# A change to a kernel

A Trainium2 kernel in Tile. Each change is traced through the code before it is run; then its result is given, and at the end why.

## The inputs

From the reference program:

~~~python
kernel_name = 'mk_prb_d2_jaxref_r4_28a8d3'
~~~

The reference program's inputs, by name, type and shape:

~~~text
L0_attn_hidden_states: float32 [4, 512, 512]
L0_attn_position_ids: int32 [4, 512]
L0_attn_q_w: float32 [512, 512]
L0_attn_k_w: float32 [512, 512]
L0_attn_v_w: float32 [512, 512]
L0_attn_o_w: float32 [512, 512]
L0_attn_W1: float32 [32, 16, 16]
L0_attn_b1: float32 [32, 1, 16]
L0_attn_ttt_norm_weight: float32 [32, 16]
L0_attn_ttt_norm_bias: float32 [32, 16]
L0_attn_ttt_lr_weight: float32 [32, 1, 512]
L0_attn_ttt_lr_bias: float32 [32, 1]
L0_attn_learnable_token_idx: float32 [16]
L0_attn_post_norm_weight: float32 [512]
L0_attn_post_norm_bias: float32 [512]
L0_ffn_gate_w: float32 [1408, 512]
L0_ffn_up_w: float32 [1408, 512]
L0_ffn_down_w: float32 [512, 1408]
L0_ffn_gate_s: float32 [1408]
L0_ffn_up_s: float32 [1408]
L0_ffn_down_s: float32 [512]
L1_attn_W_DKV: float32 [512, 128]
L1_attn_b_DKV: float32 [128]
L1_attn_W_UK: float32 [128, 2048]
L1_attn_b_UK: float32 [2048]
L1_attn_W_UV: float32 [128, 2048]
L1_attn_b_UV: float32 [2048]
L1_attn_W_DQ: float32 [512, 384]
L1_attn_b_DQ: float32 [384]
L1_attn_W_UQ: float32 [384, 2048]
L1_attn_b_UQ: float32 [2048]
L1_attn_W_QR: float32 [128, 64]
L1_attn_W_KR: float32 [128, 64]
L1_attn_W_O: float32 [2048, 512]
L1_attn_b_O: float32 [512]
L1_ffn_gate_up_proj: float32 [4, 512, 1024]
L1_ffn_down_proj: float32 [4, 512, 512]
~~~

## The kernel

This version passes the check below. Parts that the changes do not touch are left out, as marked.

~~~python
# ... lines 1 to 5 stand in the diff
from concourse import mybir
from concourse.masks import make_identity
from concourse._compat import with_exitstack
F32 = mybir.dt.float32
AF = mybir.ActivationFunctionType
ALU = mybir.AluOpType
AX = mybir.AxisListType
PSUM = bass.MemoryType.PSUM
P = 128
B, L, HS = 4, 512, 512
NT = B * L
NC = HS // P
NH, HD, K = 32, 16, 16
NM = L // K
NG = 16
W2 = NG * HD
CH = 4
CT = CH * K
NCHUNK = NM // CH
# ... lines 25 to 30 stand in the diff
NI = INTER // P
H, D, KVC, QC, RD = 16, 128, 128, 384, 64
HALF = RD // 2
THETA = 10000.0
NHG = 4
HPG = H // NHG
KQ = P - HALF
E, EI = 4, 512
@with_exitstack
def trunk_kernel(ctx: ExitStack, tc: tile.TileContext, a: dict, out: bass.AP):
    nc = tc.nc
    const = ctx.enter_context(tc.tile_pool(name="const", bufs=1))
    def load(pool, name, shape, src=None, eng=None):
# ... lines 44 to 82 stand in the diff
        ps_pj = px.enter_context(tc.tile_pool(name="b_pspj", bufs=2, space=PSUM))
        ps_ff = px.enter_context(tc.tile_pool(name="b_psff", bufs=2, space=PSUM))
        ps_dn = px.enter_context(tc.tile_pool(name="b_psdn", bufs=1, space=PSUM))
        ps_st = px.enter_context(tc.tile_pool(name="b_psst", bufs=1, space=PSUM))
        quarters = [slice(32 * q, 32 * q + 32) for q in range(4)]
        def mm(out, lhsT, rhs, start=True, stop=True):
# ... lines 89 to 230 stand in the diff
            tcols = slice(u * P, (u + 1) * P)
            def split(ap):
                return ap.rearrange("p (be al h d) -> p be al h d", be=NC, al=4, h=2)
            pk = psum()
            for be in range(NC):
                nc.tensor.transpose(pk[:, be * P : (be + 1) * P], k1[ch][:, be, tcols], ident)
            for h in range(2):
# ... lines 238 to 243 stand in the diff
            for h in range(2):
                nc.vector.tensor_add(
                    view[:, :, h, 64:128].rearrange("p be (al d) -> p be al d", d=HD),
# ... lines 247 to 252 stand in the diff
                    pl,
                    xTs[ch][:, c, tcols],
                    lrw[:, c, :].rearrange("p (al r) -> p r al", r=32)[:, :NS, :],
                    c == 0,
                    c == NC - 1,
                )
            nc.vector.tensor_add(t[:, :, 128:RW], pl, lrb_s)
            nc.scalar.activation(t[:, :, 128:RW], t[:, :, 128:RW], AF.Sigmoid)
            for b2 in range(2):
                for i in range(CH):
                    p0 = b2 * CT + i * K
# ... lines 264 to 269 stand in the diff
            ch, i = divmod(n, CH)
            kv = wk.tile([P, B, RW], F32, tag="kv", name=f"kv_{n}", bufs=3)
            nc.sync.dma_start(out=kv, in_=rows_d[ch][i].rearrange("s t b x -> (s t) b x"))
            def at(t, r):
                return t[r].rearrange("p be (b t) -> p b be t", b=B)[:, :, :, i * K : (i + 1) * K]
            sk = wk.tile([P, B, NC, 2, K], F32, tag="sk", name=f"sk_{n}")
            for h in range(2):
                nc.gpsimd.tensor_scalar_mul(sk[:, :, :, h, :], at(k1[ch], slice(0, P)), m2[:, h : h + 1])
            for al, r in enumerate(quarters):
                nc.gpsimd.tensor_copy(
                    wq_bd[r, :, al, HD:].rearrange("p (b be) t -> p b be t", b=B), at(q1[ch], r)
                )
            km = wk.tile([P, B, 4, 2, HD], F32, tag="km", name=f"km_{n}")
            for h in range(2):
                nc.gpsimd.tensor_scalar_mul(
# ... lines 285 to 289 left out
        def weights_out(n):
# ... lines 291 to 293 left out
            wh = wk.tile([P, NG, 2, HD], F32, tag="wh", name=f"wh_{n}")
# ... lines 295 to 297 left out
        def first_product(n, pre):
            pz = ps_st.tile([P, NG, 2 * HD], F32, tag="pz", name=f"pz_{n}")
# ... lines 300 to 310 left out
        def gradient(n, pz, pre):
# ... lines 312 to 327 left out
            def by_batch(ap):
                return ap.rearrange("p (b al) d -> p b (al d)", b=B)
# ... lines 330 to 343 left out
            nc.vector.scalar_tensor_tensor(u, xh, -1.0 / HD, u, ALU.mult, ALU.add)
            g = wk.tile([P, NG, HD], F32, tag="grad", name=f"grad_{n}")
            nc.vector.tensor_mul(g, u, spread(rl.rearrange("p b al -> p (b al)")))
            return g
        def update(n, g, pre):
            for be, r in enumerate(quarters):
                (nc.vector.tensor_copy if be < 2 else nc.scalar.copy)(g_bd[r, :, be, :], g[r])
            for b in range(B):
                for al, r in enumerate(quarters):
                    mm(
                        wacc[r, b].rearrange("p be d -> p (be d)"),
                        pre["km"][:, 4 * b + al, :],
                        g_bd[:, 4 * b + al].rearrange("p be d -> p (be d)"),
                        False,
                        True,
# ... lines 359 to 367 stand in the diff
            for be, r in enumerate(quarters):
                nc.vector.scalar_tensor_tensor(
                    a_bd[r, :, be, :K],
                    pz[r, :, HD:],
                    1.0,
                    mneg[r].unsqueeze(1).to_broadcast([32, NG, K]),
# ... lines 374 to 384 stand in the diff
                        a_bd[:, 4 * b + al],
                        False,
# ... lines 387 to 393 stand in the diff
            if i == CH - 1:
# ... lines 395 to 403 stand in the diff
                hid[ch] = wk.tile([P, NI, CW], F32, tag="hid", name=f"hid_{ch}", bufs=1)
            pf = ps_ff.tile([P, 2, CW], F32, tag="pf", name=f"pf_{ch}_{i}")
            for j, nm in enumerate(("wg", "wu")):
                w = wk.tile([P, NC, P], F32, tag=nm, name=f"{nm}_{ch}_{i}")
                nc.sync.dma_start(out=w, in_=a[nm][i])
                for c in range(NC):
                    mm(pf[:, j, :], w[:, c, :], xTs[ch][:, c, :], c == 0, c == NC - 1)
            sg = wk.tile([P, CW], F32, tag="sg", name=f"sg_{ch}_{i}")
            nc.scalar.activation(sg, pf[:, 0, :], AF.Silu, scale=gs[:, i : i + 1])
# ... lines 413 to 452 stand in the diff
                half = zb[:, 2 * j : 2 * j + 2].rearrange("p c t -> p (c t)")
                pv = psum()
                mm(pv, ones16, sq[:, 2 * j : 2 * j + 2].rearrange("p c t -> p (c t)"))
                rs = wk.tile([P, 512], F32, tag="pn_rs", name=f"pn_rs_{ch}_{j}", bufs=1)
                nc.scalar.activation(rs, pv, AF.Sqrt, bias=eps_ttt, scale=1.0)
                nc.vector.reciprocal(rs, rs)
                nc.vector.tensor_mul(half, half, rs)
            for be in range(NC):
                nc.scalar.activation(
# ... lines 462 to 472 stand in the diff
                for be in range(NC):
                    mm(pt[:, u : u + 1], sq[:, be, u * P : (u + 1) * P], onesd[:, :1], be == 0, be == NC - 1)
            nc.scalar.activation(rt, pt[:, :2], AF.Sqrt, bias=eps_ttt, scale=1.0)
            nc.vector.reciprocal(rt, rt)
            for u in range(2):
                po = psum()
                for be in range(NC):
                    mm(po, zb[:, be, u * P : (u + 1) * P], wo[:, be, :], be == 0, be == NC - 1)
                t = yf.pop((ch, u))
                nc.vector.scalar_tensor_tensor(t, po, rt[:, u : u + 1], t, ALU.mult, ALU.add)
                for b2 in range(2):
# ... lines 484 to 591 stand in the diff
                    nc.tensor.matmul(
                        po,
                        lhsT=inter[:, i, b * P : (b + 1) * P],
                        rhs=dn[:, i, :],
                        start=(i == 0),
                        stop=(i == EI // P - 1),
                    )
                nc.vector.tensor_add(y[b][:, e, :], po, y[b][:, e, :])
                nc.gpsimd.tensor_add(y[b][:, e, :], y[b][:, e, :], bo)
    with ExitStack() as px:
        one = px.enter_context(tc.tile_pool(name="e_one", bufs=1))
        wk = px.enter_context(tc.tile_pool(name="e_wk", bufs=2))
        ps_pj = px.enter_context(tc.tile_pool(name="e_pspj", bufs=3, space=PSUM))
        ps_sc = px.enter_context(tc.tile_pool(name="e_pssc", bufs=3, space=PSUM))
        ps_tr = px.enter_context(tc.tile_pool(name="e_pstr", bufs=2, space=PSUM))
        scale = 1.0 / math.sqrt(D)
# ... lines 608 to 613 left out
        def head_bias(name, wr):
            bias = load(one, name, [P, H])
            pb = ps_pj.tile([P, L], F32, tag="pj", name=f"pb_{name}")
# ... lines 617 to 623 left out
        for b in range(B):
            pt = ps_tr.tile([P, E, P], F32, tag="tr", name=f"lv_tr_{b}")
# ... lines 626 to 628 left out
        def turned(w, nm):
            pt = ps_tr.tile([P, HPG, P], F32, tag="tr", name=f"ptw_{nm}")
# ... lines 631 to 635 left out
        def group_weights(hg):
# ... lines 637 to 650 left out
            ow = wk.tile([P, HPG, HS], F32, tag="ow", name=f"ow_{hg}", bufs=1)
# ... lines 652 to 673 left out
        def queries_keys(hg, b, h, w):
            nm = f"{hg}_{b}_{h}"
# ... lines 676 to 691 left out
        def softmax(qT, kT, nm):
            pr = wk.tile([P, E, L], F32, tag="pr", name=f"prob_{nm}")
            for i in range(E):
                ps = ps_sc.tile([P, L], F32, tag="sc", name=f"sc_{nm}_{i}")
# ... lines 696 to 703 left out
        def context(pr, b, ctxT, h, nm):
            prT = wk.tile([P, E, L], F32, tag="prT", name=f"prT_{nm}")
            for i in range(E):
                pt = ps_tr.tile([P, E, P], F32, tag="tr", name=f"tr_{nm}_{i}")
# ... lines 708 to 716 left out
        def project_out(hg, b, w, ctxT):
            for e in range(E):
                po = ps_pj.tile([P, HS], F32, tag="pj", name=f"po_{hg}_{b}_{e}")
# ... lines 720 to 731 left out
        ws, cs, qk, probs = {}, {}, {}, {}
        ws[0] = group_weights(0)
        for i in range(len(units) + 2):
            if i < len(units):
                hg, b, h = units[i]
# ... lines 737 to 761 left out
        "tinv": np.tile((np.float32(1.0) / (i + 1).astype(np.float32))[None], (P, 1)),
# ... lines 763 to 767 left out
    hg, bp, h2 = np.meshgrid(np.arange(4), np.arange(2), np.arange(2), indexing="ij")
    head = hg.reshape(-1)[None, :] * 8 + q[:, None] * 2 + h2.reshape(-1)[None, :]
    w1 = inp["L0_attn_W1"][head, r16[:, None]].reshape(P, W2)
    b1 = inp["L0_attn_b1"][head, 0].reshape(P, W2)
    gamma = inp["L0_attn_ttt_norm_weight"][head].reshape(P, W2)
    beta = inp["L0_attn_ttt_norm_bias"][head].reshape(P, W2)
# ... lines 774 to 776 left out
    cols = (np.arange(H)[:, None] * D + perm[None, :]).reshape(-1)
# ... lines 778 to 834 left out
~~~

## The check

Each version is built for the chip and then run in the instruction-level simulator with its race detector on. The run must end, and the outputs must be finite and agree with the reference within bounds. A version can fail by a data race, a semaphore race, a deadlock, NaN or inf, wrong values, a read of memory that it has not written, or a refusal by the build. The simulator fills memory that was never written with NaN and refuses most reads of bytes that still belong to an earlier tile. Tile gives a tile its slot at its first write; tiles of one tag take their slots in the order in which the code first writes them, while other ready work may be reordered; a deadlock over slots is found when the kernel is built.

## Change 1, to the kernel above

~~~diff
--- before.py
+++ after.py
@@ -1,5 +1,6 @@
 import math
 from contextlib import ExitStack
+from itertools import chain
 import numpy as np
 import concourse.bass as bass
 import concourse.tile as tile
@@ -25,6 +26,8 @@
 CW = B * CT
 NS = 8
 RW = 2 * 64 + 4
+START = 17.0
+STEP_A, STEP_B, STEP_C = 11.0, 4.0, 8.0
 TTT_EPS = 1e-6
 LN_EPS = 1e-5
 INTER = 1408
@@ -44,39 +47,20 @@
         t = pool.tile(shape, F32, tag=name, name=name)
         (eng or nc.sync).dma_start(out=t, in_=a[name] if src is None else src)
         return t
-    def bcast_row(pool, name, n, src=None):
-        t = pool.tile([P, n], F32, tag=name, name=name)
-        row = a[name] if src is None else src
-        nc.gpsimd.dma_start(out=t, in_=row.unsqueeze(0).to_broadcast([P, n]))
-        return t
     ident = const.tile([P, P], F32, tag="ident", name="ident")
     make_identity(nc, ident)
     eps_ln = const.tile([P, 1], F32, tag="eps_ln", name="eps_ln")
     nc.vector.memset(eps_ln, LN_EPS)
     dram = ctx.enter_context(tc.tile_pool(name="dram", bufs=1, space=bass.MemoryType.DRAM))
     yd = dram.tile([B, L, HS], F32, tag="yd", name="yd")
+    xe_d = dram.tile([2 * NCHUNK, P, NC, E, 32], F32, tag="xe_d", name="xe_d")
+    bo = const.tile([P, HS], F32, tag="bo", name="bo")
+    wdkv = load(const, "W_DKV", [P, NC, KVC], a["W_DKV"].rearrange("(c p) o -> p c o", p=P), nc.gpsimd)
+    wdq = load(const, "W_DQ", [P, NC, QC], a["W_DQ"].rearrange("(c p) o -> p c o", p=P), nc.gpsimd)
     eps_ttt = const.tile([P, 1], F32, tag="eps_ttt", name="eps_ttt")
     nc.vector.memset(eps_ttt, TTT_EPS)
     def rows_of(ap, b):
         return ap[b].rearrange("(j e) d -> j e d", e=E)
-    def layernorm_T(src, wk, psp, b, put):
-        st = wk.tile([P, E, 6], F32, tag="ln_st", name=f"ln_st{b}")
-        mv = wk.tile([P, E, 2], F32, tag="ln_mv", name=f"ln_mv{b}")
-        for e in range(E):
-            nc.vector.bn_stats(out=st[:, e, :], in_=src[:, e, :])
-            nc.vector.bn_aggr(out=mv[:, e, :], in_=st[:, e, :])
-        rs = wk.tile([P, E], F32, tag="ln_rs", name=f"ln_rs{b}")
-        nc.scalar.activation(rs, mv[:, :, 1], AF.Sqrt, bias=eps_ln, scale=1.0)
-        nc.vector.reciprocal(rs, rs)
-        for e in range(E):
-            xn = wk.tile([P, HS], F32, tag="ln_xn", name=f"ln_xn{b}_{e}")
-            nc.vector.tensor_scalar(
-                xn, src[:, e, :], mv[:, e, 0:1], rs[:, e : e + 1], ALU.subtract, ALU.mult
-            )
-            pt = psp.tile([P, NC, P], F32, tag="ln_pt", name=f"ln_pt{b}_{e}")
-            for c in range(NC):
-                nc.tensor.transpose(pt[:, c, :], xn[:, c * P : (c + 1) * P], ident)
-            put(e, pt)
     with ExitStack() as px:
         one = px.enter_context(tc.tile_pool(name="b_one", bufs=1))
         wk = px.enter_context(tc.tile_pool(name="b_wk", bufs=2))
@@ -89,142 +73,108 @@
             nc.tensor.matmul(out, lhsT=lhsT, rhs=rhs, start=start, stop=stop, skip_group_check=True)
         def psum():
             return ps_pj.tile([P, 512], F32, tag="pj", name="pj")
-        def norm(ch):
-            xT = wk.tile([P, NC, CW], F32, tag="xT", name=f"xT{ch}", bufs=3)
-            for u in range(2):
-                xt = wk.tile([P, HS], F32, tag="xt", name=f"xt{ch}_{u}")
-                load_rows(xt, a["x"], ch, u)
-                st = wk.tile([P, 6], F32, tag="ln_st", name=f"ln_st{ch}_{u}")
-                mv = wk.tile([P, 2], F32, tag="ln_mv", name=f"ln_mv{ch}_{u}")
-                nc.vector.bn_stats(out=st, in_=xt)
-                nc.vector.bn_aggr(out=mv, in_=st)
-                rs = wk.tile([P, 1], F32, tag="ln_rs", name=f"ln_rs{ch}_{u}")
-                nc.scalar.activation(rs, mv[:, 1:2], AF.Sqrt, bias=eps_ln, scale=1.0)
-                nc.vector.reciprocal(rs, rs)
-                nc.vector.tensor_scalar(xt, xt, mv[:, 0:1], rs, ALU.subtract, ALU.mult)
-                pt = psum().rearrange("p (c t) -> p c t", c=NC)
-                for c in range(NC):
-                    nc.tensor.transpose(pt[:, c, :], xt[:, c * P : (c + 1) * P], ident)
-                nc.scalar.copy(xT[:, :, u * P : (u + 1) * P], pt)
-            return xT
+        xTs, xns = {}, {}
         def load_rows(t, src, ch, u):
             for b2 in range(2):
                 nc.sync.dma_start(
                     out=t[b2 * CT : (b2 + 1) * CT, :], in_=src[2 * u + b2, ch * CT : (ch + 1) * CT, :]
                 )
-        xTs = {0: norm(0)}
+        def row_norm(dst, src, nm):
+            st = wk.tile([P, 6], F32, tag="ln_st", name=f"ln_st{nm}")
+            mv = wk.tile([P, 2], F32, tag="ln_mv", name=f"ln_mv{nm}")
+            nc.vector.bn_stats(out=st, in_=src)
+            nc.vector.bn_aggr(out=mv, in_=st)
+            rs = wk.tile([P, 1], F32, tag="ln_rs", name=f"ln_rs{nm}")
+            nc.scalar.activation(rs, mv[:, 1:2], AF.Sqrt, bias=eps_ln, scale=1.0)
+            nc.vector.reciprocal(rs, rs)
+            nc.vector.tensor_scalar(dst, src, mv[:, 0:1], rs, ALU.subtract, ALU.mult)
+        def transposed(src):
+            pt = psum().rearrange("p (c t) -> p c t", c=NC)
+            for c in range(NC):
+                nc.tensor.transpose(pt[:, c, :], src[:, c * P : (c + 1) * P], ident)
+            return pt
+        def norm_rows(ch):
+            for u in range(2):
+                xt = wk.tile([P, HS], F32, tag="xt", name=f"xt{ch}_{u}", bufs=4)
+                load_rows(xt, a["x"], ch, u)
+                row_norm(xt, xt, f"{ch}_{u}")
+                xns[ch, u] = xt
+        def norm_turn(ch):
+            xTs[ch] = wk.tile([P, NC, CW], F32, tag="xT", name=f"xT{ch}", bufs=3)
+            for u in range(2):
+                nc.scalar.copy(xTs[ch][:, :, u * P : (u + 1) * P], transposed(xns.pop((ch, u))))
+                yield 0.6
+        norm_rows(0)
         wk_w = load(one, "wk", [P, NC, HS], a["wk"].rearrange("(c p) o -> p c o", p=P))
-        wv_w = load(one, "wv", [P, NC, HS], a["wv"].rearrange("(c p) o -> p c o", p=P), nc.scalar)
-        wq_w = load(one, "wq", [P, NC, HS], a["wq"].rearrange("(c p) o -> p c o", p=P))
-        lrw = load(one, "lrw", [P, NC, P], a["lrw"].rearrange("(c p) m -> p c m", p=P), nc.scalar)
-        lrb = bcast_row(one, "lrb", P, a["lrb"].rearrange("p o -> (p o)"))
-        m2 = load(one, "m2", [P, 2])
-        bones = load(one, "bones", [P, P])
-        cmask = load(one, "cmask", [P, 2, K])
-        tinv = load(one, "tinv", [P, K])
-        tok = bcast_row(one, "tok", K)
+        wv_w = load(one, "wv", [P, NC, HS], a["wv"].rearrange("(c p) o -> p c o", p=P))
         def by_head(name):
             return a[name].rearrange("(al r) (be bp h d) -> al r be bp h d", al=4, be=4, bp=2, h=2)[:, 0, :, 0]
-        def channel_row(name):
-            t = one.tile([P, NC, 4, 32], F32, tag=f"{name}_row", name=f"{name}_row")
-            for be in range(NC):
-                row = by_head(name)[:, be].rearrange("al h d -> al (h d)")
-                nc.gpsimd.dma_start(out=t[:, be], in_=row.unsqueeze(0).to_broadcast([P, 4, 32]))
-            return t.rearrange("p be al x -> p (be al x)")
-        def token_rows(name):
-            t = one.tile([P, 4, HD], F32, tag=f"{name}_tok", name=f"{name}_tok")
-            for be in range(NC):
-                for h in range(2):
-                    s = be * 2 + h
-                    nc.sync.dma_start(
-                        out=t[16 * s : 16 * s + 16], in_=by_head(name)[:, be, h].unsqueeze(0).to_broadcast([16, 4, HD])
-                    )
-            return t
-        def by_channel(name):
-            t = one.tile([P, NC], F32, tag=f"{name}_ch", name=f"{name}_ch")
-            for al in range(4):
-                nc.sync.dma_start(out=t[quarters[al], :], in_=by_head(name)[al].rearrange("be h d -> (h d) be"))
-            return t
-        gamma_row = channel_row("gamma")
-        gbeta_row = channel_row("beta")
-        g2 = token_rows("gamma")
-        b0 = token_rows("b1")
+        row = one.tile([1, 3, HS], F32, tag="row", name="row")
+        rows_small = one.tile([1, P + K], F32, tag="row_s", name="row_s")
+        for j, name in enumerate(("gamma", "beta")):
+            nc.scalar.dma_start(
+                out=row[:, j].rearrange("o (be al x) -> o be al x", be=NC, al=4),
+                in_=by_head(name).rearrange("al be h d -> be al (h d)").unsqueeze(0),
+            )
+        nc.scalar.dma_start(out=rows_small[:, :P], in_=a["lrb"].rearrange("p o -> o p"))
+        nc.scalar.dma_start(out=rows_small[:, P:], in_=a["tok"].unsqueeze(0))
+        bones = load(one, "bones", [P, P], eng=nc.scalar)
+        m2 = load(one, "m2", [P, 2], eng=nc.scalar)
+        gamma_row = one.tile([P, HS], F32, tag="gamma_row", name="gamma_row")
+        gbeta_row = one.tile([P, HS], F32, tag="gbeta_row", name="gbeta_row")
+        lrw = load(one, "lrw", [P, NC, P], a["lrw"].rearrange("(c p) m -> p c m", p=P))
+        wq_w = load(one, "wq", [P, NC, HS], a["wq"].rearrange("(c p) o -> p c o", p=P))
+        one_row = one.tile([1, P], F32, tag="one_row", name="one_row")
+        nc.vector.memset(one_row, 1.0)
+        def spread_row(dst, src):
+            pr = psum()[:, : src.shape[-1]]
+            mm(pr, one_row, src)
+            nc.vector.tensor_copy(dst, pr)
+        spread_row(gamma_row, row[:, 0])
+        spread_row(gbeta_row, row[:, 1])
+        lrb = one.tile([P, P + K], F32, tag="lrb", name="lrb")
+        spread_row(lrb, rows_small)
+        tok = lrb[:, P:]
+        sel8 = one.tile([NS, P], F32, tag="sel8", name="sel8")
+        tok8 = one.tile([NS, 2, 4, HD], F32, tag="tok8", name="tok8")
+        for h in range(2):
+            r = slice(4 * h, 4 * h + 4)
+            nc.gpsimd.dma_start(
+                out=sel8[r], in_=a["bones"].rearrange("(be h r) p -> h be r p", be=4, h=2)[h, :, 0]
+            )
+            for j, name in enumerate(("gamma", "b1")):
+                nc.gpsimd.dma_start(out=tok8[r, j], in_=by_head(name)[:, :, h].rearrange("al be d -> be al d"))
         w0 = one.tile([P, NC, HD], F32, tag="w0", name="w0")
         for al in range(4):
             for h in range(2):
                 src = a["W1"].rearrange("p (be bp h d) -> p be bp h d", be=4, bp=2, h=2)
                 p0 = 32 * al + 16 * h
-                nc.scalar.dma_start(out=w0[p0 : p0 + 16], in_=src[32 * al : 32 * al + 16, :, 0, h, :])
+                nc.gpsimd.dma_start(out=w0[p0 : p0 + 16], in_=src[32 * al : 32 * al + 16, :, 0, h, :])
+        cmask = load(one, "cmask", [P, 2, K], eng=nc.gpsimd)
+        tinv = load(one, "tinv", [P, K], eng=nc.gpsimd)
+        by_tok = one.tile([P, 2, 4, HD], F32, tag="by_tok", name="by_tok")
         nc.vector.tensor_mul(gbeta_row, gbeta_row, gamma_row)
         nc.vector.tensor_sub(wv_w, wk_w, wv_w)
         nc.vector.tensor_mul(wv_w, wv_w, gamma_row.unsqueeze(1).to_broadcast([P, NC, HS]))
         lrb_s = one.tile([P, NS, 4], F32, tag="lrb_s", name="lrb_s")
-        nc.vector.tensor_copy(lrb_s, lrb.rearrange("p (al r) -> p r al", r=32)[:, :NS, :])
-        nc.vector.tensor_add(tok, tok, tinv)
-        nc.vector.tensor_scalar(tok, tok, 0.0, 1.0 / HD, ALU.max, ALU.mult)
-        ntok = one.tile([P, 1], F32, tag="ntok", name="ntok")
-        nc.vector.tensor_scalar_mul(ntok, tok[:, K - 1 : K], -1.0)
-        m2n = one.tile([P, 2], F32, tag="m2n", name="m2n")
-        nc.vector.tensor_scalar_mul(m2n, m2, ntok)
-        mneg = one.tile([P, K], F32, tag="mneg", name="mneg")
-        nc.vector.tensor_add(mneg, cmask[:, 0, :], cmask[:, 1, :])
-        nc.vector.tensor_mul(mneg, mneg, tok)
-        nc.vector.tensor_mul(g2, g2, g2)
-        def centre(t):
-            s = one.tile([P, 4], F32, tag="cen", name="cen")
-            nc.vector.tensor_reduce(s, t, AX.X, ALU.add)
-            nc.vector.scalar_tensor_tensor(
-                t, s.unsqueeze(2).to_broadcast([P, 4, HD]), -1.0 / HD, t, ALU.mult, ALU.add
-            )
-        centre(w0)
-        centre(b0)
-        wacc = ps_st.tile([P, B, NC, HD], F32, tag="wacc", name="wacc")
-        mm(wacc, ident, w0.unsqueeze(1).to_broadcast([P, B, NC, HD]))
-        gsum = one.tile([P, B, 4, HD], F32, tag="gsum", name="gsum")
-        nc.vector.tensor_scalar_mul(gsum, b0.unsqueeze(1).to_broadcast([P, B, 4, HD]), 1.0 / HD)
-        def zeroed(name, shape):
-            t = one.tile(shape, F32, tag=name, name=name)
-            nc.gpsimd.memset(t, 0.0)
-            return t
-        wq_bd = zeroed("wq_bd", [P, NG, 4, 2 * HD])
-        g_bd = zeroed("g_bd", [P, NG, 4, HD])
-        a_bd = zeroed("a_bd", [P, NG, 4, K + 1])
-        for be, r in enumerate(quarters):
-            nc.vector.tensor_copy(a_bd[r, :, be, K : K + 1], ntok[r].unsqueeze(1).to_broadcast([32, NG, 1]))
-        bias_o = one.tile([P, NG], F32, tag="bias_o", name="bias_o")
-        bsel = one.tile([P, 4], F32, tag="bsel", name="bsel")
-        nc.vector.tensor_add(
-            bsel,
-            bones.rearrange("p (be h t) -> p be h t", be=4, h=2)[:, :, 0, 0],
-            bones.rearrange("p (be h t) -> p be h t", be=4, h=2)[:, :, 1, 0],
-        )
-        b0h = one.tile([P, 4, 2, HD], F32, tag="b0h", name="b0h")
-        for h in range(2):
-            nc.vector.tensor_scalar(b0h[:, :, h, :], b0, m2[:, h : h + 1], 1.0 / HD, ALU.mult, ALU.mult)
-        pb = psum()
-        for b in range(B):
-            for al in range(4):
-                mm(
-                    pb[quarters[b], :NG].rearrange("p (be al) -> p be al", be=4)[:, :, al],
-                    b0h[:, al].rearrange("p h d -> p (h d)"),
-                    bsel,
-                )
-        nc.vector.tensor_copy(bias_o, pb[:, :NG])
+        nc.vector.tensor_copy(lrb_s, lrb[:, :P].rearrange("p (al r) -> p r al", r=32)[:, :NS, :])
+        for _ in norm_turn(0):
+            pass
         rows_d = [dram.tile([CH, NS, K, B, RW], F32, tag=f"rows{ch}", name=f"rows{ch}") for ch in range(NCHUNK)]
         z_d = [dram.tile([NC * P, B, CT], F32, tag=f"z{ch}", name=f"z{ch}") for ch in range(NCHUNK)]
         k1, q1, rows = {}, {}, {}
         def features(ch, w, got, tag, bufs):
-            t = wk.tile([P, NC, CW], F32, tag=tag, name=f"{tag}_{ch}", bufs=bufs)
+            t = got[ch] = wk.tile([P, NC, CW], F32, tag=tag, name=f"{tag}_{ch}", bufs=bufs)
             for be in range(NC):
                 pp = psum()[:, :CW]
                 for c in range(NC):
                     mm(pp, w[:, c, be * P : (be + 1) * P], xTs[ch][:, c, :], c == 0, c == NC - 1)
                 nc.scalar.copy(t[:, be, :], pp)
-            got[ch] = t
+                yield 1.72
         def keys(ch):
-            features(ch, wk_w, k1, "k1", 2)
+            return features(ch, wk_w, k1, "k1", 2)
         def queries(ch):
-            features(ch, wq_w, q1, "q1", 3)
+            return features(ch, wq_w, q1, "q1", 3)
         def token_tile(ch, u):
             t = wk.tile([P, NS, RW], F32, tag="rows", name=f"rows_{ch}_{u}")
             view = t.rearrange("p (be h) x -> p be h x", h=2)
@@ -238,6 +188,7 @@
                 nc.scalar.copy(
                     view[:, :, h, 0:64].rearrange("p be (al d) -> p be al d", d=HD), split(pk)[:, :, :, h, :]
                 )
+            yield 0.6
             pv = psum()
             for c in range(NC):
                 mm(pv, xTs[ch][:, c, tcols], wv_w[:, c, :], c == 0, c == NC - 1)
@@ -247,6 +198,7 @@
                     split(pv)[:, :, :, h, :],
                     split(gbeta_row)[:, :, :, h, :],
                 )
+            yield 3.43
             pl = psum()[:, : NS * 4].rearrange("p (s al) -> p s al", s=NS)
             for c in range(NC):
                 mm(
@@ -264,6 +216,7 @@
                     nc.sync.dma_start(
                         out=rows_d[ch][i, :, :, 2 * u + b2, :].rearrange("s t x -> t s x"), in_=t[p0 : p0 + K]
                     )
+            yield 1.0
         def spread(ap):
             return ap.unsqueeze(2).to_broadcast([P, NG, HD])
         def prepare(n):
@@ -359,9 +312,14 @@
                     )
             flat = gsum.rearrange("p b al d -> p (b al) d")
             nc.vector.scalar_tensor_tensor(flat, g, ntok, flat, ALU.mult, ALU.add)
-        zch = {}
-        def emit_out(n, g, pz, wh):
-            ch, i = divmod(n, CH)
+        zch, zbs = {}, {}
+        def queries_out(n, wh):
+            po = ps_st.tile([P, NC, 4, K + 1], F32, tag="pso", name=f"pso_{n}")
+            for b, r in enumerate(quarters):
+                for be in range(NC):
+                    mm(po[r, be, :, :K], wh[:, 4 * b + be, :], wq_bd[:, 4 * b + be, :, HD:], be == 0, False)
+            return po
+        def out_operands(n, g, pz):
             gh = wk.tile([P, NG, 2, HD], F32, tag="gh", name=f"gh_{n}")
             for h in range(2):
                 nc.gpsimd.tensor_scalar_mul(gh[:, :, h, :], g, m2[:, h : h + 1])
@@ -374,11 +332,11 @@
                     ALU.add,
                     ALU.mult,
                 )
-            po = ps_st.tile([P, NC, 4, K + 1], F32, tag="pso", name=f"pso_{n}")
-            for b, r in enumerate(quarters):
-                for be in range(NC):
-                    mm(po[r, be, :, :K], wh[:, 4 * b + be, :], wq_bd[:, 4 * b + be, :, HD:], be == 0, False)
-                for al in range(4):
+            return gh
+        def emit_out(n, po, gh):
+            ch, i = divmod(n, CH)
+            for al in range(4):
+                for b, r in enumerate(quarters):
                     mm(
                         po[r, :, al, :],
                         gh[:, 4 * b + al].rearrange("p h d -> p (h d)"),
@@ -387,7 +345,7 @@
                         True,
                     )
             if i == 0:
-                zch[ch] = wk.tile([P, NG, CT], F32, tag="zch", name=f"zch_{ch}")
+                zch[ch] = wk.tile([P, NG, CT], F32, tag="zch", name=f"zch_{ch}", bufs=1)
             flat = po.rearrange("p be al t -> p (be al) t")
             nc.vector.tensor_add(zch[ch][:, :, i * K : (i + 1) * K], flat[:, :, :K], spread(bias_o))
             nc.vector.tensor_add(bias_o, bias_o, flat[:, :, K])
@@ -395,9 +353,12 @@
                 dst = z_d[ch].rearrange("(x hd) b t -> hd x b t", hd=32)
                 for b, r in enumerate(quarters):
                     nc.sync.dma_start(out=dst[:, :, b, :], in_=zch[ch][r])
-        gs = load(one, "gs", [P, NI])
-        us = load(one, "us", [P, NI])
-        dsc = bcast_row(one, "dsc", HS)
+                zbs[ch] = wk.tile([P, NC, CW], F32, tag="zb", name=f"zb_{ch}", bufs=1)
+                nc.sync.dma_start(out=zbs[ch], in_=z_d[ch].rearrange("(be p) b t -> p be (b t)", p=P))
+        gs = load(one, "gs", [P, NI], eng=nc.gpsimd)
+        us = load(one, "us", [P, NI], eng=nc.gpsimd)
+        dsc = one.tile([P, HS], F32, tag="dsc", name="dsc")
+        nc.gpsimd.dma_start(out=row[:, 2], in_=a["dsc"].unsqueeze(0))
         hid, yf = {}, {}
         def gate_up(ch, i):
             if i == 0:
@@ -413,40 +374,79 @@
             nc.vector.scalar_tensor_tensor(
                 hid[ch][:, i, :], pf[:, 1, :], us[:, i : i + 1], sg, ALU.mult, ALU.mult
             )
+            yield 3.43
         def down(ch, u):
             xr = wk.tile([P, HS], F32, tag="xr", name=f"xr_{ch}_{u}")
             load_rows(xr, a["x"], ch, u)
             pd = ps_dn.tile([P, HS], F32, tag="pd", name=f"pd_{ch}_{u}")
             for i in range(NI):
-                w = wk.tile([P, HS], F32, tag="wd", name=f"wd_{ch}_{u}_{i}", bufs=3)
+                w = wk.tile([P, HS], F32, tag="wd", name=f"wd_{ch}_{u}_{i}", bufs=4)
                 nc.sync.dma_start(out=w, in_=a["wd"][i * P : (i + 1) * P, :])
                 mm(pd, hid[ch][:, i, u * P : (u + 1) * P], w, i == 0, i == NI - 1)
+                if i in (3, 7):
+                    yield 3.43
             t = wk.tile([P, HS], F32, tag="yf", name=f"yf_{ch}_{u}", bufs=4)
             nc.vector.tensor_mul(t, pd, dsc)
             nc.gpsimd.tensor_add(xr, xr, brow)
             nc.gpsimd.tensor_add(t, t, xr)
             yf[ch, u] = t
-        gamma_ch = by_channel("gamma")
-        beta_ch = by_channel("beta")
-        pnw = load(one, "pnw", [P, NC])
-        pnb = load(one, "pnb", [P, NC])
-        wo = load(one, "wo", [P, NC, HS], a["wo"].rearrange("(c p) o -> p c o", p=P))
+            yield 2.57
+        ch8 = one.tile([NS, 4, 32], F32, tag="ch8", name="ch8")
+        for j, name in enumerate(("gamma", "beta")):
+            nc.gpsimd.dma_start(
+                out=ch8[4 * j : 4 * j + 4], in_=by_head(name).rearrange("al be h d -> be al (h d)")
+            )
+        by_ch = one.tile([P, NS], F32, tag="by_ch", name="by_ch")
+        gamma_ch, beta_ch = by_ch[:, :NC], by_ch[:, NC:]
+        pnw = load(one, "pnw", [P, NC], eng=nc.gpsimd)
+        pnb = load(one, "pnb", [P, NC], eng=nc.gpsimd)
+        wo = one.tile([P, NC, HS], F32, tag="wo", name="wo")
         ones16 = one.tile([P, P], F32, tag="ones16", name="ones16")
         nc.vector.tensor_scalar_mul(ones16, bones, 1.0 / HD)
         onesd = one.tile([P, P], F32, tag="onesd", name="onesd")
         nc.vector.memset(onesd, 1.0 / HS)
-        pr = psum()
-        for c in range(NC):
-            pnb_b = wk.tile([P, P], F32, tag="pnb_b", name=f"pnb_b{c}")
-            nc.vector.tensor_copy(pnb_b, pnb[:, c : c + 1].to_broadcast([P, P]))
-            mm(pr, pnb_b, wo[:, c, :], c == 0, c == NC - 1)
         brow = one.tile([P, HS], F32, tag="brow", name="brow")
-        nc.vector.tensor_copy(brow, pr)
-        for c in range(NC):
-            nc.vector.tensor_scalar_mul(wo[:, c, :], wo[:, c, :], pnw[:, c : c + 1])
+        def finish_constants():
+            nc.sync.dma_start(out=wo, in_=a["wo"].rearrange("(c p) o -> p c o", p=P))
+            spread_row(dsc, row[:, 2])
+            pt = psum()[:, :NS]
+            nc.tensor.transpose(pt, ch8.rearrange("s al x -> s (al x)"), ident[:NS, :NS])
+            nc.vector.tensor_copy(by_ch, pt)
+            yield 1.0
+            pr = psum()
+            for c in range(NC):
+                pnb_b = wk.tile([P, P], F32, tag="pnb_b", name=f"pnb_b{c}")
+                nc.vector.tensor_copy(pnb_b, pnb[:, c : c + 1].to_broadcast([P, P]))
+                mm(pr, pnb_b, wo[:, c, :], c == 0, c == NC - 1)
+            nc.vector.tensor_copy(brow, pr)
+            for c in range(NC):
+                nc.vector.tensor_scalar_mul(wo[:, c, :], wo[:, c, :], pnw[:, c : c + 1])
+            yield 3.43
+        ones32 = one.tile([P, P], F32, tag="ones32", name="ones32")
+        nc.vector.memset(ones32, 1.0 / 32)
+        buv16 = one.tile([H, D], F32, tag="buv16", name="buv16")
+        nc.gpsimd.dma_start(out=buv16, in_=a["b_UV"].rearrange("(h d) -> h d", d=D))
+        buv_b = one.tile([P, H, 32], F32, tag="buv_b", name="buv_b")
+        nc.gpsimd.dma_start(out=bo, in_=a["b_O"].unsqueeze(0).to_broadcast([P, HS]))
+        def value_bias(hg):
+            if hg == 0:
+                pt = psum()[:, :H]
+                nc.tensor.transpose(pt, buv16, ident[:H, :H])
+                nc.vector.tensor_copy(buv_b, pt.unsqueeze(2).to_broadcast([P, H, 32]))
+            pb = psum()
+            for h, r in enumerate(quarters):
+                w = wk.tile([P, HS], F32, tag="wd", name=f"wob_{hg}_{h}", bufs=4)
+                nc.sync.dma_start(out=w, in_=a["W_O"][(4 * hg + h) * D : (4 * hg + h + 1) * D, :])
+                mm(pb[r], buv_b[:, 4 * hg + h, :], w)
+            part = wk.tile([P, HS], F32, tag="xt", name=f"bo_part{hg}", bufs=4)
+            nc.vector.tensor_copy(part, pb)
+            yield 1.3
+            pb = psum()
+            mm(pb, ones32, part)
+            nc.vector.tensor_add(bo, pb, bo)
+            yield 0.86
         def finish(ch):
-            zb = wk.tile([P, NC, CW], F32, tag="zb", name=f"zb_{ch}", bufs=1)
-            nc.sync.dma_start(out=zb, in_=z_d[ch].rearrange("(be p) b t -> p be (b t)", p=P))
+            zb = zbs.pop(ch)
             sq = wk.tile([P, NC, CW], F32, tag="pn_sq", name=f"pn_sq_{ch}", bufs=1)
             nc.scalar.activation(sq, zb, AF.Square)
             for j in range(2):
@@ -462,11 +462,13 @@
                     zb[:, be], zb[:, be], AF.Identity, bias=beta_ch[:, be : be + 1], scale=gamma_ch[:, be : be + 1]
                 )
             nc.gpsimd.tensor_add(zb, zb, q1[ch])
+            yield 1.72
             pm = psum()[:, :CW]
             for be in range(NC):
                 mm(pm, onesd, zb[:, be], be == 0, be == NC - 1)
             nc.vector.tensor_sub(zb, zb, pm.unsqueeze(1).to_broadcast([P, NC, CW]))
             nc.scalar.activation(sq, zb, AF.Square)
+            yield 1.72
             pt = psum()
             rt = wk.tile([P, 2], F32, tag="pn_rt", name=f"pn_rt_{ch}")
             for u in range(2):
@@ -484,108 +486,183 @@
                     nc.sync.dma_start(
                         out=yd[2 * u + b2, ch * CT : (ch + 1) * CT, :], in_=t[b2 * CT : (b2 + 1) * CT, :]
                     )
-        keys(0)
-        queries(0)
-        for u in range(2):
-            token_tile(0, u)
+                xt = wk.tile([P, HS], F32, tag="xt", name=f"x1_{ch}_{u}", bufs=4)
+                row_norm(xt, t, f"1_{ch}_{u}")
+                xns[ch, u] = xt
+                yield 4.4
+            for u in range(2):
+                xs = wk.tile([P, NC, E, 32], F32, tag="xs", name=f"xs_{ch}_{u}")
+                nc.scalar.copy(xs, transposed(xns.pop((ch, u))).rearrange("p c (j e) -> p c e j", e=E))
+                nc.sync.dma_start(out=xe_d[2 * ch + u], in_=xs)
+                yield 0.6
+        def between(ch):
+            fin = finish(ch - 1) if ch > 0 else iter(())
+            for i in range(NI):
+                yield from gate_up(ch, i)
+                if i == NI - 3:
+                    yield from take(fin, 1)
+            if ch == 0:
+                yield from finish_constants()
+            nxt = iter(())
+            if ch + 1 < NCHUNK:
+                nxt = chain(
+                    norm_turn(ch + 1), keys(ch + 1), token_tile(ch + 1, 0), token_tile(ch + 1, 1), queries(ch + 1)
+                )
+            extra = value_bias(ch - 1) if 1 <= ch <= NHG else iter(())
+            for u in range(2):
+                dn = down(ch, u)
+                for j in range(3):
+                    yield from take(nxt, 2)
+                    yield from take(dn, 1)
+                    yield from take(fin, 1)
+            yield from extra
+            yield from nxt
+            yield from fin
+            if ch + 2 < NCHUNK:
+                norm_rows(ch + 2)
+        def take(it, k):
+            for _ in range(k):
+                v = next(it, None)
+                if v is not None:
+                    yield v
+        work = chain(*(between(ch) for ch in range(NCHUNK)))
+        due = 0.0
+        def fill(us):
+            nonlocal due
+            due += us
+            while due > 0 and (v := next(work, None)) is not None:
+                due -= v
+        norm_rows(1)
+        for _ in chain(keys(0), token_tile(0, 0), token_tile(0, 1), queries(0)):
+            pass
+        nc.vector.tensor_add(tok, tok, tinv)
+        nc.vector.tensor_scalar(tok, tok, 0.0, 1.0 / HD, ALU.max, ALU.mult)
+        ntok = one.tile([P, 1], F32, tag="ntok", name="ntok")
+        nc.vector.tensor_scalar_mul(ntok, tok[:, K - 1 : K], -1.0)
+        m2n = one.tile([P, 2], F32, tag="m2n", name="m2n")
+        nc.vector.tensor_scalar_mul(m2n, m2, ntok)
+        mneg = one.tile([P, K], F32, tag="mneg", name="mneg")
+        nc.vector.tensor_add(mneg, cmask[:, 0, :], cmask[:, 1, :])
+        nc.vector.tensor_mul(mneg, mneg, tok)
+        pt = psum()[:, :P]
+        mm(pt, sel8, tok8.rearrange("s j al d -> s (j al d)"))
+        nc.vector.tensor_copy(by_tok.rearrange("p j al d -> p (j al d)"), pt)
+        g2, b0 = by_tok[:, 0], by_tok[:, 1]
+        nc.vector.tensor_mul(g2, g2, g2)
+        def centre(t):
+            s = one.tile([P, 4], F32, tag="cen", name="cen")
+            nc.vector.tensor_reduce(s, t, AX.X, ALU.add)
+            nc.vector.scalar_tensor_tensor(
+                t, s.unsqueeze(2).to_broadcast([P, 4, HD]), -1.0 / HD, t, ALU.mult, ALU.add
+            )
+        centre(w0)
+        centre(b0)
+        wacc = ps_st.tile([P, B, NC, HD], F32, tag="wacc", name="wacc")
+        mm(wacc, ident, w0.unsqueeze(1).to_broadcast([P, B, NC, HD]))
+        gsum = one.tile([P, B, 4, HD], F32, tag="gsum", name="gsum")
+        nc.vector.tensor_scalar_mul(gsum, b0.unsqueeze(1).to_broadcast([P, B, 4, HD]), 1.0 / HD)
+        def zeroed(name, shape):
+            t = one.tile(shape, F32, tag=name, name=name)
+            nc.gpsimd.memset(t, 0.0)
+            return t
+        wq_bd = zeroed("wq_bd", [P, NG, 4, 2 * HD])
+        g_bd = zeroed("g_bd", [P, NG, 4, HD])
+        a_bd = zeroed("a_bd", [P, NG, 4, K + 1])
+        for be, r in enumerate(quarters):
+            nc.vector.tensor_copy(a_bd[r, :, be, K : K + 1], ntok[r].unsqueeze(1).to_broadcast([32, NG, 1]))
+        bias_o = one.tile([P, NG], F32, tag="bias_o", name="bias_o")
+        bsel = one.tile([P, 4], F32, tag="bsel", name="bsel")
+        nc.vector.tensor_add(
+            bsel,
+            bones.rearrange("p (be h t) -> p be h t", be=4, h=2)[:, :, 0, 0],
+            bones.rearrange("p (be h t) -> p be h t", be=4, h=2)[:, :, 1, 0],
+        )
+        b0h = one.tile([P, 4, 2, HD], F32, tag="b0h", name="b0h")
+        for h in range(2):
+            nc.vector.tensor_scalar(b0h[:, :, h, :], b0, m2[:, h : h + 1], 1.0 / HD, ALU.mult, ALU.mult)
+        pb = psum()
+        for b in range(B):
+            for al in range(4):
+                mm(
+                    pb[quarters[b], :NG].rearrange("p (be al) -> p be al", be=4)[:, :, al],
+                    b0h[:, al].rearrange("p h d -> p (h d)"),
+                    bsel,
+                )
+        nc.vector.tensor_copy(bias_o, pb[:, :NG])
+        fill(START)
         pre = prepare(0)
         for n in range(NM):
-            ch, i = divmod(n, CH)
             wh = weights_out(n)
             pz = first_product(n, pre)
+            po = queries_out(n, wh)
             g = gradient(n, pz, pre)
+            gh = out_operands(n, g, pz)
+            fill(STEP_A)
             update(n, g, pre)
-            emit_out(n, g, pz, wh)
-            more = ch + 1 < NCHUNK
-            if i == 0:
-                if more:
-                    xTs[ch + 1] = norm(ch + 1)
-                for j in range(6):
-                    gate_up(ch, j)
-            elif i == 1:
-                if more:
-                    keys(ch + 1)
-                for j in range(6, NI):
-                    gate_up(ch, j)
-            elif i == 2:
-                if more:
-                    for u in range(2):
-                        token_tile(ch + 1, u)
-                    queries(ch + 1)
-                down(ch, 0)
-            else:
-                if ch > 0:
-                    finish(ch - 1)
-                down(ch, 1)
+            fill(STEP_B)
+            emit_out(n, po, gh)
+            fill(STEP_C)
             if n + 1 < NM:
                 pre = prepare(n + 1)
-        finish(NCHUNK - 1)
-    ypool = ctx.enter_context(tc.tile_pool(name="ypool", bufs=1))
+        for _ in chain(work, finish(NCHUNK - 1)):
+            pass
+    ypool = ctx.enter_context(tc.tile_pool(name="ypool", bufs=1, reuse_waits="tile"))
     y = [ypool.tile([P, E, HS], F32, tag=f"y{b}", name=f"y{b}") for b in range(B)]
-    for b in range(B):
-        nc.sync.dma_start(out=y[b], in_=rows_of(yd, b))
-    lat = ctx.enter_context(tc.tile_pool(name="lat", bufs=1))
+    lat = ctx.enter_context(tc.tile_pool(name="lat", bufs=1, reuse_waits="tile"))
     ckv = lat.tile([P, B, L], F32, tag="ckv", name="ckv")
     cq = lat.tile([P, QC // P, B, L], F32, tag="cq", name="cq")
-    with tc.tile_pool(name="d_one", bufs=1) as one, tc.tile_pool(
-        name="d_wk", bufs=2
+    with tc.tile_pool(name="d_one", bufs=1, reuse_waits="tile") as one, tc.tile_pool(
+        name="d_wk", bufs=2, reuse_waits="tile"
     ) as wk, tc.tile_pool(name="d_ps", bufs=2, space=PSUM) as psp:
-        wdkv = load(one, "W_DKV", [P, NC, KVC], a["W_DKV"].rearrange("(c p) o -> p c o", p=P))
-        wdq = load(one, "W_DQ", [P, NC, QC], a["W_DQ"].rearrange("(c p) o -> p c o", p=P))
-        bdkv = load(one, "b_DKV", [P, 1])
-        bdq = load(one, "b_DQ", [P, QC // P])
-        bo = bcast_row(one, "b_O", HS)
-        xe = one.tile([P, NC, E, B, P], F32, tag="xe", name="xe")
-        buv = load(one, "b_UV", [P, H], a["b_UV"].rearrange("(h p) -> p h", p=P))
-        buv_b = one.tile([P, H, P], F32, tag="buv_b", name="buv_b")
-        nc.vector.tensor_copy(buv_b, buv.unsqueeze(2).to_broadcast([P, H, P]))
-        pbo = psp.tile([P, HS], F32, tag="po", name="pbo")
-        for h in range(H):
-            ow = wk.tile([P, HS], F32, tag="ow_h", name=f"ow_{h}")
-            nc.scalar.dma_start(out=ow, in_=a["W_O"][h * D : (h + 1) * D, :])
-            nc.tensor.matmul(pbo, lhsT=buv_b[:, h, :], rhs=ow, start=(h == 0), stop=(h == H - 1))
-        nc.vector.tensor_add(bo, pbo, bo)
+        xe = one.tile([P, 2 * NCHUNK, NC, E, 32], F32, tag="xe", name="xe")
+        for k in range(2 * NCHUNK):
+            nc.sync.dma_start(out=xe[:, k], in_=xe_d[k])
+        bdkv = load(one, "b_DKV", [P, 1], eng=nc.gpsimd)
+        bdq = load(one, "b_DQ", [P, QC // P], eng=nc.gpsimd)
         def weights(e):
             gu = wk.tile([P, NC, 2 * EI], F32, tag="gu", name=f"gu_{e}")
             nc.sync.dma_start(out=gu, in_=a["gu"][e].rearrange("(c p) o -> p c o", p=P))
             dn = wk.tile([P, EI // P, HS], F32, tag="dn", name=f"dn_{e}")
             nc.scalar.dma_start(out=dn, in_=a["dn"][e].rearrange("(c p) o -> p c o", p=P))
             return gu, dn
+        def product(e, ps, w, col):
+            for c in range(NC):
+                nc.tensor.matmul(
+                    ps, lhsT=w[:, c, col : col + P], rhs=xe[:, :, c, e, :], start=(c == 0), stop=(c == NC - 1)
+                )
+        def by_chunk(ap):
+            return ap.rearrange("p (k b j) -> p k b j", k=NCHUNK, b=B)
+        def by_batch(ap):
+            return ap.rearrange("p b (k j) -> p k b j", k=NCHUNK)
+        ws = {0: weights(0)}
         for b in range(B):
-            def put(e, pt, b=b):
-                nc.scalar.copy(xe[:, :, e, b, :], pt)
-            layernorm_T(y[b], wk, psp, b, put)
+            nc.sync.dma_start(out=y[b], in_=rows_of(yd, b))
         for e in range(E):
-            gu, dn = weights(e)
-            def product(ps, w, col):
-                for c in range(NC):
-                    nc.tensor.matmul(
-                        ps,
-                        lhsT=w[:, c, col : col + P],
-                        rhs=xe[:, c, e].rearrange("p b j -> p (b j)"),
-                        start=(c == 0),
-                        stop=(c == NC - 1),
-                    )
             for m in range(1 + QC // P):
-                pl = psp.tile([P, B * P], F32, tag="ln_pt", name=f"lat_{e}_{m}")
-                src = pl.rearrange("p (b j) -> p b j", b=B)
+                pl = psp.tile([P, B * P], F32, tag="pl", name=f"lat_{e}_{m}")
+                cols = slice(e * P, (e + 1) * P)
                 if m == 0:
-                    product(pl, wdkv, 0)
-                    nc.vector.tensor_scalar_add(ckv[:, :, e * P : (e + 1) * P], src, bdkv)
+                    product(e, pl, wdkv, 0)
+                    dst, bias = ckv[:, :, cols], bdkv
                 else:
-                    product(pl, wdq, (m - 1) * P)
-                    nc.vector.tensor_scalar_add(
-                        cq[:, m - 1, :, e * P : (e + 1) * P], src, bdq[:, m - 1 : m]
-                    )
+                    product(e, pl, wdq, (m - 1) * P)
+                    dst, bias = cq[:, m - 1, :, cols], bdq[:, m - 1 : m]
+                nc.vector.tensor_scalar_add(by_batch(dst), by_chunk(pl), bias)
+        for e in range(E):
+            gu, dn = ws.pop(e)
+            if e + 1 < E:
+                ws[e + 1] = weights(e + 1)
             inter = wk.tile([P, EI // P, B * P], F32, tag="inter", name=f"inter_{e}")
             for i in range(EI // P):
                 pg = psp.tile([P, B * P], F32, tag="pg", name=f"epg_{e}_{i}")
-                product(pg, gu, i * P)
+                product(e, pg, gu, i * P)
                 pu = psp.tile([P, B * P], F32, tag="pu", name=f"epu_{e}_{i}")
-                product(pu, gu, EI + i * P)
+                product(e, pu, gu, EI + i * P)
                 sg = wk.tile([P, B * P], F32, tag="sg", name=f"esg_{e}_{i}")
                 nc.scalar.activation(sg, pg, AF.Silu)
-                nc.vector.tensor_mul(inter[:, i, :], pu, sg)
+                nc.vector.tensor_mul(
+                    by_batch(inter[:, i].rearrange("p (b j) -> p b j", b=B)), by_chunk(pu), by_chunk(sg)
+                )
             for b in range(B):
                 po = psp.tile([P, HS], F32, tag="po", name=f"epo_{e}_{b}")
                 for i in range(EI // P):
~~~

### Trace

1. Hunks in order.
   - Import `chain`; constants `START = 17.0` and steps 11, 4, 8.
   - Trunk head: `bcast_row` and `layernorm_T` go; `xe_d` is new; `bo`, `wdkv`, `wdq` move up.
   - `norm` splits into `norm_rows` (tag `xt`, bufs=4) and the generator `norm_turn`; constants arrive by `spread_row` through PSUM tag `pj`.
   - `features` (tags `k1` bufs 2, `q1` bufs 3) and `token_tile` become generators.
   - `emit_out` splits into `queries_out`, `out_operands`, `emit_out`; `zch` gets bufs=1; `zb` is first written in `emit_out`.
   - `gate_up`, `down` (`wd` bufs=4), `finish_constants`, `value_bias`, `finish` become generators.
   - `between`, `take`, `fill` replace the fixed placement of work by a time budget; setup moves after `queries(0)`.
   - The expert phase loads `xe` from `xe_d`, in chunk order; pools get `reuse_waits="tile"`.

2. Constants: does each new name have a writer first? `row[:, 0]` and `row[:, 1]` get their DMAs before `spread_row`; `row[:, 2]` is loaded from `dsc` before `fill(START)`. `spread_row` is a one-partition matmul into `psum()`, copied out by VectorE: legal. `brow` and `dsc` are written in `finish_constants`, which `between(0)` yields from before creating `down(0, 0)`. `by_ch` is first read by `finish(0)`, later still. These close.

3. PSUM: `pj` 2, `pf` 2, `pd` 1, and `pz`, `pso`, `wacc` one each make 8 banks. Does any generator hold a `pj` tile over a `yield`? In `token_tile`, `pk`, `pv` and `pl` are each read out before the following yield; in `finish`, `pm` is subtracted before `yield 1.72`. Only `pd` spans yields, and the two `down` runs are sequential. Closed.

4. `pso`: `queries_out` uses `start` at `be == 0` and none after. The Trainium skill's PSUM page says a first matmul clears the bank's bits in the written quadrants, so `be` 1 to 3 overwrite and the later `emit_out` products add. Column `K` still has clear bits after `queries_out`, so its first product overwrites. Sound.

5. Slots of `xt` (4): could a write wait on a later reader? `norm_rows(ch + 2)` leaves two live tiles; the next `between` turns both with the first `take(nxt, 2)`, before `finish` reaches its `x1` tiles. Two `x1` plus one `bo_part` make at most three. No cycle.

6. Now the pacing. `fill` runs `work` until `due` is not positive, so the work emitted is the shortest prefix whose yielded sum reaches the total budget. After step n the budget is 17 + 23(n+1). `prepare(4c)` therefore sees 17 + 92c. The question: is all of `norm_turn`, `keys`, `token_tile`, `queries` for chunk c emitted by then? Nothing but `fill` drives it; there is no forced drain before `prepare`.

7. Cost of `between`. NI = 1408/128 = 11, so `gate_up` gives 11 × 3.43 = 37.73. Two `down` give 2 × (3.43 + 3.43 + 2.57) = 18.86. `nxt` gives 1.2 + 6.88 + 2 × 5.03 + 6.88 = 25.02. `finish` gives 1.72 × 2 + 4.4 × 2 + 0.6 × 2 = 13.44. `value_bias` gives 2.16 for ch 1 to 4. `finish_constants` gives 4.43 for ch 0.

   Sums: ch 0 is 86.04; ch 1 to 4 are 97.21 each; ch 5 and 6 are 95.05 each.

8. Ends against budgets.
   - between(0): 86.04, `prepare(4)` at 109.
   - between(1): 183.25, `prepare(8)` at 201.
   - between(2): 280.46, `prepare(12)` at 293.
   - between(3): 377.67, `prepare(16)` at 385.
   - between(4): 474.88, `prepare(20)` at 477.
   - between(5): 569.93, `prepare(24)` at 569.
   - between(6): 664.98, `prepare(28)` at 661.

   The margin shrinks each chunk and then turns negative.

9. Tail order inside `between`. `nxt` has 2 + 4 + 3 + 3 + 4 = 16 yields; the six loop trips take 12, so exactly the four `queries` pieces are left. `finish` has 6 yields: one at `i == NI - 3`, five in the loop. So the last 4 × 1.72 = 6.88 of `between` is `queries(ch + 1)`.

   For ch 5: before the last piece the sum is 568.21, below 569, so `due` is 0.79 and the last piece is emitted before its yield. Chunk 6 is complete.

   For ch 6: the sum before `queries(7)` is 658.10. After be 0 it is 659.82, `due` 1.18, so be 1 runs and the sum is 661.54, `due` −0.54. The loop stops. Pieces be 2 and be 3 are not emitted.

10. Reader. `prepare(28)` has `ch, i = divmod(n, CH)`, giving ch 7, i 0, and copies `at(q1[ch], r)` into `wq_bd`. `at` returns `t[r].rearrange("p be (b t) -> p b be t", b=B)` with every `be`. `got[ch]` is assigned at the tile call, so `q1[7]` exists in Python and no KeyError stops it. Its slot was given at the be 0 write; be 2 and be 3 of it have no writer ahead of this read in the code. Can dependency tracking supply the write? No: it orders a read after earlier-traced writes; the be 2 and be 3 copies are traced later, in `fill(STEP_A)` of n = 28, and only wait behind the read.

11. What those bytes hold: tag `q1` has bufs=3 and its tiles come in chunk order, so `q1[7]` takes the slot of `q1[4]`. be 2 and be 3 are 2 × 256 fp32 per partition still belonging to `q1[4]`, which the simulator refuses to have read.

12. Could a lagging schedule fail earlier elsewhere? `zb` (bufs=1) is rewritten at `emit_out(4c+3)`; `finish(c − 1)` ends within the loop of `between(c)`. For c = 5 the budget there is 561, and the loop part ends at 563.05; `finish` takes its last useful piece one trip earlier and its last `zb` read two pieces before that, so the slot is free. For c = 6, budget 653 against loop end 658.10: the last trip is 2 × 1.0-sized or smaller `nxt` pieces plus 2.57 of `down`, and `zb`'s last read lies several trips earlier, in the fourth `finish` piece. No cycle appears. `finish(c − 1)` starting early is excluded too: finish(0) starts at 116.91, after `emit_out(3)` at 101.

13. Weighing: expert reordering by `by_chunk` (k, b, j) agrees with `2 * ch + u` and `b2`. The fault at `prepare(28)` depends only on Python-time arithmetic, so it is met on every schedule: a read into the half of `q1[7]` that is not yet written, over bytes of `q1[4]`. Forecast: the simulator refuses this read.

Verdict before the run: it reads memory that it has not written, or goes out of bounds (chance of passing: 6 in 100).

### Result

The version was refused by the build.

~~~text
ValueError: Not enough space for pool "b_wk" with 138.4375 kb per partition, max_allocated=0 in MemoryType.SB. There was 122.34375 kb per partition left
  Pool allocated at kernel.py:66
  line 909, in kernel: trunk_kernel(tc, args, out)
~~~

## Trying a fix

The message is about SBUF space: `b_wk` asks for 138.4375 kB per partition and 122.34375 is left, so 16.09375 is missing. No step of the trace adds up SBUF. The change puts `W_DKV` (2 kB) and `W_DQ` (6 kB) in `const`, live through this phase, and adds to `b_one` the tile `row`, whose `[1, 3, HS]` reserves 6 kB on every partition, and `row_s` with 0.5625. `b_wk` itself grows by `xs`, `xt` and `wd`. A repair has to free over 16.09 kB. The two weights are read only in the expert phase; each row can be loaded into partition 0 of the tile it is spread into; `xT` never has more than two live tiles, yet holds three slots. Steps 8 to 11 name a further fault: 664.98 of work against 661 at `prepare(28)`; the budget must cover it.

~~~diff
--- before.py
+++ after.py
@@ -27,5 +27,5 @@
 NS = 8
 RW = 2 * 64 + 4
-START = 17.0
+START = 25.0
 STEP_A, STEP_B, STEP_C = 11.0, 4.0, 8.0
 TTT_EPS = 1e-6
@@ -56,6 +56,4 @@
     xe_d = dram.tile([2 * NCHUNK, P, NC, E, 32], F32, tag="xe_d", name="xe_d")
     bo = const.tile([P, HS], F32, tag="bo", name="bo")
-    wdkv = load(const, "W_DKV", [P, NC, KVC], a["W_DKV"].rearrange("(c p) o -> p c o", p=P), nc.gpsimd)
-    wdq = load(const, "W_DQ", [P, NC, QC], a["W_DQ"].rearrange("(c p) o -> p c o", p=P), nc.gpsimd)
     eps_ttt = const.tile([P, 1], F32, tag="eps_ttt", name="eps_ttt")
     nc.vector.memset(eps_ttt, TTT_EPS)
@@ -101,5 +99,5 @@
                 xns[ch, u] = xt
         def norm_turn(ch):
-            xTs[ch] = wk.tile([P, NC, CW], F32, tag="xT", name=f"xT{ch}", bufs=3)
+            xTs[ch] = wk.tile([P, NC, CW], F32, tag="xT", name=f"xT{ch}", bufs=2)
             for u in range(2):
                 nc.scalar.copy(xTs[ch][:, :, u * P : (u + 1) * P], transposed(xns.pop((ch, u))))
@@ -110,17 +108,16 @@
         def by_head(name):
             return a[name].rearrange("(al r) (be bp h d) -> al r be bp h d", al=4, be=4, bp=2, h=2)[:, 0, :, 0]
-        row = one.tile([1, 3, HS], F32, tag="row", name="row")
-        rows_small = one.tile([1, P + K], F32, tag="row_s", name="row_s")
-        for j, name in enumerate(("gamma", "beta")):
+        gamma_row = one.tile([P, HS], F32, tag="gamma_row", name="gamma_row")
+        gbeta_row = one.tile([P, HS], F32, tag="gbeta_row", name="gbeta_row")
+        lrb = one.tile([P, P + K], F32, tag="lrb", name="lrb")
+        for dst, name in ((gamma_row, "gamma"), (gbeta_row, "beta")):
             nc.scalar.dma_start(
-                out=row[:, j].rearrange("o (be al x) -> o be al x", be=NC, al=4),
+                out=dst[:1, :].rearrange("o (be al x) -> o be al x", be=NC, al=4),
                 in_=by_head(name).rearrange("al be h d -> be al (h d)").unsqueeze(0),
             )
-        nc.scalar.dma_start(out=rows_small[:, :P], in_=a["lrb"].rearrange("p o -> o p"))
-        nc.scalar.dma_start(out=rows_small[:, P:], in_=a["tok"].unsqueeze(0))
+        nc.scalar.dma_start(out=lrb[:1, :P], in_=a["lrb"].rearrange("p o -> o p"))
+        nc.scalar.dma_start(out=lrb[:1, P:], in_=a["tok"].unsqueeze(0))
         bones = load(one, "bones", [P, P], eng=nc.scalar)
         m2 = load(one, "m2", [P, 2], eng=nc.scalar)
-        gamma_row = one.tile([P, HS], F32, tag="gamma_row", name="gamma_row")
-        gbeta_row = one.tile([P, HS], F32, tag="gbeta_row", name="gbeta_row")
         lrw = load(one, "lrw", [P, NC, P], a["lrw"].rearrange("(c p) m -> p c m", p=P))
         wq_w = load(one, "wq", [P, NC, HS], a["wq"].rearrange("(c p) o -> p c o", p=P))
@@ -131,8 +128,7 @@
             mm(pr, one_row, src)
             nc.vector.tensor_copy(dst, pr)
-        spread_row(gamma_row, row[:, 0])
-        spread_row(gbeta_row, row[:, 1])
-        lrb = one.tile([P, P + K], F32, tag="lrb", name="lrb")
-        spread_row(lrb, rows_small)
+        spread_row(gamma_row, gamma_row[:1, :])
+        spread_row(gbeta_row, gbeta_row[:1, :])
+        spread_row(lrb, lrb[:1, :])
         tok = lrb[:, P:]
         sel8 = one.tile([NS, P], F32, tag="sel8", name="sel8")
@@ -359,5 +355,5 @@
         us = load(one, "us", [P, NI], eng=nc.gpsimd)
         dsc = one.tile([P, HS], F32, tag="dsc", name="dsc")
-        nc.gpsimd.dma_start(out=row[:, 2], in_=a["dsc"].unsqueeze(0))
+        nc.gpsimd.dma_start(out=dsc[:1, :], in_=a["dsc"].unsqueeze(0))
         hid, yf = {}, {}
         def gate_up(ch, i):
@@ -409,5 +405,5 @@
         def finish_constants():
             nc.sync.dma_start(out=wo, in_=a["wo"].rearrange("(c p) o -> p c o", p=P))
-            spread_row(dsc, row[:, 2])
+            spread_row(dsc, dsc[:1, :])
             pt = psum()[:, :NS]
             nc.tensor.transpose(pt, ch8.rearrange("s al x -> s (al x)"), ident[:NS, :NS])
@@ -618,4 +614,6 @@
         for k in range(2 * NCHUNK):
             nc.sync.dma_start(out=xe[:, k], in_=xe_d[k])
+        wdkv = load(one, "W_DKV", [P, NC, KVC], a["W_DKV"].rearrange("(c p) o -> p c o", p=P), nc.gpsimd)
+        wdq = load(one, "W_DQ", [P, NC, QC], a["W_DQ"].rearrange("(c p) o -> p c o", p=P), nc.gpsimd)
         bdkv = load(one, "b_DKV", [P, 1], eng=nc.gpsimd)
         bdq = load(one, "b_DQ", [P, QC // P], eng=nc.gpsimd)
~~~

`b_wk` falls to 134.4375 kB and the space left rises to 136.90625, so the pool fits. The copy out of PSUM follows the matmul that reads the same row. With 25 at the start, `prepare(28)` meets a budget of 669 against 664.98, while `finish(0)` at 116.91 still follows `emit_out(3)` at 109. What remains at risk is code the refusal hid: pool options, matmul shapes in the expert phase, and order over slots. Chance of passing: 66 in 100.

The patched version passed the check.

The run confirms that the pools now fit and that no second fault is left for the check; the patched version was not run on a chip. The patch cures the fault for the check. It gives up the early load of `wdkv` and `wdq` and one `xT` slot. `START = 25.0` was not run alone, and leaves 4.02 of budget at `prepare(28)`. Nothing enforces that margin: a drain before `prepare(n + 1)` would.

## Why change 1 failed

The deciding rule comes from the message: a pool must fit in what the earlier open pools leave. About 208 KiB usable per partition is the Trainium skill's SBUF figure, and a tile of one partition still reserves its bytes on all 128.

Before the change `wdkv`, `wdq` and `bo` lived in `d_one`, a pool opened after `b_wk` had closed.

The pacing has a rule of its own: a reader needs its writers earlier in the code, and a time budget supplies that only where it exceeds the sum yielded before the last writing piece. For `prepare(28)` that sum is 663.26, since `fill` emits a piece while `due` is still positive. Before the change `queries(ch + 1)` stood in the loop at `i == 2`, so every piece came before `prepare` of that chunk.

On a chip. The build refuses this version, so no program exists and nothing reaches a chip.

The trace in hindsight. No step added up SBUF. Step 1 noted "`wdkv`, `wdq` move up" and step 2 asked only who writes `row[:, 0]`, taking for granted that everything fits. The printed shapes decide it. The large printed tiles of `b_wk` come to 132.4375 KiB (`xT` 12, `q1` 12, `hid` 11, `rows` 8.25 and so on), and the printed tiles of `const` and `b_one` to about 85 KiB. That is about 217 KiB against roughly 208, before any tile in a line left out.

The pacing fault of steps 8 to 11 recounts correctly: 658.10 + 1.72 + 1.72 = 661.54 against a budget of 661, so two pieces of `queries(7)` come after `prepare(28)`. It was not run, since the build stopped first, so the forecast of step 13, a read refused by the simulator, was wrong for this version. The patched version does not have it: with `START = 25.0` every `prepare(4c)` has a budget above the end of `between(c - 1)`.

Step 12 is wrong in a detail: the last trip's `nxt` pieces are 3.43 and 1.0, not "1.0-sized or smaller".

To carry over. When a change moves weights into a pool that lives through the whole kernel, adds one-partition tiles or raises `bufs`, add up bytes per partition over all pools open together, counting a [1, N] tile in full, before tracing any schedule.
